# A change to a kernel

A Trainium2 kernel in raw Bass. Each change is traced through the code before it is run; then its result is given, and at the end why.

## The inputs

From the reference program:

~~~python
kernel_name = 'mk_conv_preact_d1_conv_nchw1024_r2_cbe761'
_drawn_inputs = setup_inputs
def setup_inputs(seed: int=0):
    np.random.seed(seed)
    _w = jnp.asarray
    def _rec_inputs():
        import jax
        import jax.numpy as jnp
        _gk = jax.random.key(seed)
        x = -8.268e-05 + 0.9999 * jax.random.normal(jax.random.fold_in(_gk, 1), (32, 512, 28, 28), jnp.float32)
        return x
    x = _rec_inputs()
    def _L0_conv_setup():
        import jax, jax.numpy as jnp
        import numpy as np
        GROUPS = 4
        WEIGHT_LEVELS = 16
        ACT_LEVELS = 16
        BN_EPS = 1e-05
        def ste_round(v):
            return v + jax.lax.stop_gradient(jnp.round(v) - v)
        key = jax.random.key(seed)
        k_x, k_w = jax.random.split(key)
        B, C, H, W = (32, 512, 28, 28)
        Cg = C // GROUPS
        x = jax.random.normal(k_x, (B, C, H, W), dtype=jnp.float32)
        weight = jax.random.normal(k_w, (C, Cg), dtype=jnp.float32) * 0.05
        return {'x': x, 'weight': weight, 'lW': jnp.float32(-0.15), 'uW': jnp.float32(0.15), 'lA': jnp.float32(-2.0), 'uA': jnp.float32(2.0), 'gamma': jnp.ones((C,), jnp.float32), 'beta': jnp.zeros((C,), jnp.float32), 'running_mean': jnp.zeros((C,), jnp.float32), 'running_var': jnp.ones((C,), jnp.float32)}
    _L0_conv_all = _L0_conv_setup()
    _L0_conv_in = {k: v for k, v in _L0_conv_all.items() if k in ('weight', 'lW', 'uW', 'lA', 'uA', 'gamma', 'beta', 'running_mean', 'running_var')}
    del _L0_conv_all
    return {'x': x, 'L0_conv_weight': _L0_conv_in['weight'], 'L0_conv_lW': _L0_conv_in['lW'], 'L0_conv_uW': _L0_conv_in['uW'], 'L0_conv_lA': _L0_conv_in['lA'], 'L0_conv_uA': _L0_conv_in['uA'], 'L0_conv_gamma': _L0_conv_in['gamma'], 'L0_conv_beta': _L0_conv_in['beta'], 'L0_conv_running_mean': _L0_conv_in['running_mean'], 'L0_conv_running_var': _L0_conv_in['running_var']}
def setup_inputs(seed=0):
    import zlib
    import numpy as np
    out = dict(_drawn_inputs(seed))
    spreads = {'L0_conv_gamma': (1.0, 0.2),
     'L0_conv_beta': (0.0, 0.28),
     'L0_conv_running_mean': (0.0, 0.271),
     'L0_conv_running_var': (1.0, 0.2)}
    factors = {}
    for name, (base, spread) in spreads.items():
        noise = np.random.default_rng([zlib.crc32(name.encode()), seed]).standard_normal(out[name].shape)
        drawn = base * np.exp(spread * noise) if base else spread * noise
        out[name] = jnp.asarray(drawn.astype(out[name].dtype))
    for name, factor in factors.items():
        out[name] = (out[name] * factor).astype(out[name].dtype)
    return out
~~~

## The kernel

This version passes the check below.

~~~python
from contextlib import ExitStack
import concourse.bass as bass
from concourse import mybir
ALU = mybir.AluOpType
ACT = mybir.ActivationFunctionType
AXIS = mybir.AxisListType
F32 = mybir.dt.float32
BF16 = mybir.dt.bfloat16
I16 = mybir.dt.int16
P = 128
CONV_GROUPS = 4
NORM_GROUPS = 32
NORM_EPS = 1e-5
BN_EPS = 1e-5
LEVELS = 16
TOP = float(LEVELS - 1)
RING = 12
PARTS = 3
AHEAD = 5
SINGLE = 2
HELPED = 4
ACT_STORES = 30
SETS = 3
SUBSETS = 4
DMA = 16
def fused_norm_quantised_conv(nc, x, weight, limits, channel_params, out):
    B, C, H, W = x.shape
    G = CONV_GROUPS
    HW = H * W
    HALF = HW // 2
    PER_NORM = C // NORM_GROUPS
    COUNT = HW // SUBSETS
    PAIRS = B // 2
    assert C == G * P and B % 2 == 0 and HALF <= nc.vector.BN_STATS_FMAX and HALF % 2 == 0
    x_v = x.rearrange("b (g p) h w -> b p g (h w)", p=P)
    out_v = out.rearrange("b (g p) h w -> b p g (h w)", p=P)
    def stats_on_dve(u):
        return 3 if u < 2 else 2
    def quant_on_act(n):
        return 2 if n == 0 else 3
    def affine_on_act(n):
        return 2 if n >= B - HELPED else 0
    def y_pool_until(n):
        return sum(G - affine_on_act(i) for i in range(n + 1))
    def y_act_until(n):
        return sum(affine_on_act(i) for i in range(n + 1))
    def q_act_until(n):
        return sum(quant_on_act(i) for i in range(n + 1))
    def q_pool_until(n):
        return sum(G - quant_on_act(i) for i in range(n + 1))
    def squares_until(u):
        return sum(2 * (G - stats_on_dve(i)) for i in range(u + 1))
    def squares_before(n):
        return sum(G - stats_on_dve(i // 2) for i in range(n))
    def halves_until(u):
        return sum(4 * stats_on_dve(i) for i in range(u + 1))
    def output_group(g):
        return (g + G - 1) % G
    with ExitStack() as ctx:
        def sb(name, shape, dtype):
            return ctx.enter_context(nc.sbuf_tensor(name, shape, dtype))
        def ps(name, shape, dtype):
            return ctx.enter_context(nc.psum_tensor(name, shape, dtype))
        def sem(name):
            return ctx.enter_context(nc.semaphore(name))
        images = sb("images", [P, RING, G, HW], F32)
        levels = sb("levels", [P, 2, G, HW], I16)
        codes = sb("codes", [P, 2, G, HW], BF16)
        stats = sb("stats", [P, 2, 2, G, SUBSETS, 3], F32)
        sums = sb("sums", [P, 2, 2, 2, G], F32)
        unused = sb("unused", [P, 2, HW], BF16)
        gmean = sb("gmean", [P, 2, 2, G], F32)
        dev = sb("dev", [P, 2, G, SUBSETS], F32)
        dev2 = sb("dev2", [P, 2, G, SUBSETS], F32)
        half_var = sb("half_var", [P, 2 * G], F32)
        std = sb("std", [P, 2, G], F32)
        rough = sb("rough", [P, 2, G], F32)
        newt = sb("newt", [P, 3, 2 * G], F32)
        three_halves = sb("three_halves", [P, 2 * G], F32)
        minus_half = sb("minus_half", [P, G], F32)
        norm = sb("norm", [P, 2, 2 * G], F32)
        scaled = sb("scaled", [P, 2, 2, 2 * G], F32)
        coef = sb("coef", [P, 2, 2, 2, 2 * G], F32)
        coef_mul = sb("coef_mul", [P, 2, 2], F32)
        coef_add = sb("coef_add", [P, 2, 2, 2 * G], F32)
        w_raw = sb("w_raw", [P, G, P], F32)
        w_lev = sb("w_lev", [P, G, P], I16)
        w_rest = sb("w_rest", [P, G, P], F32)
        w_t = sb("w_t", [P, PARTS, G, P], BF16)
        rows = sb("rows", [4 * G, P], F32)
        limit_row = sb("limit_row", [1, 4], F32)
        one_row = sb("one_row", [1, P], F32)
        cols = sb("cols", [P, 5, G], F32)
        bounds = cols[:, 4]
        w_rng = sb("w_rng", [P, 2], F32)
        a_rng = sb("a_rng", [P, 2], F32)
        bn = sb("bn", [P, 5, G], F32)
        floor = sb("floor", [P, G], F32)
        eps = sb("eps", [P, 2], F32)
        early = sb("early", [P, 1], F32)
        ident = sb("ident", [P, P], F32)
        avg = sb("avg", [P, P], F32)
        avg_one = sb("avg_one", [P, P], F32)
        avg_n = sb("avg_n", [P, P], F32)
        prod = ps("prod", [P, SETS, 2, 512], F32)
        mean_ps = ps("mean_ps", [P, 512], F32)
        var_ps = ps("var_ps", [P, 512], F32)
        prep_ps = prod[:, 0, 0].rearrange("p (g o) -> p g o", g=G)
        cols_ps = prod[:, 1, 0]
        first_loaded = [[sem(f"first_loaded{n}_{g}") for g in range(G)] for n in range(SINGLE)]
        x_loaded = [sem(f"x_loaded{j}") for j in range(RING)]
        stored = [sem(f"stored{j}") for j in range(RING)]
        rows_in = sem("rows_in")
        limits_in = sem("limits_in")
        weights_in = sem("weights_in")
        eps_done = sem("eps_done")
        consts_done = sem("consts_done")
        cols_turned = sem("cols_turned")
        cols_done = sem("cols_done")
        ranges_done = sem("ranges_done")
        floor_done = sem("floor_done")
        w_scaled = sem("w_scaled")
        w_turned = sem("w_turned")
        w_ready = sem("w_ready")
        prep_step = sem("prep_step")
        consts_step = sem("consts_step")
        bn_done = sem("bn_done")
        bn_summed = sem("bn_summed")
        summed = sem("summed")
        squared = sem("squared")
        mean_done = sem("mean_done")
        gmean_done = sem("gmean_done")
        dev_step = sem("dev_step")
        dev_done = sem("dev_done")
        var_done = sem("var_done")
        std_done = sem("std_done")
        rough_done = sem("rough_done")
        coef_step = sem("coef_step")
        coef_done = sem("coef_done")
        q_act = sem("q_act")
        q_pool = sem("q_pool")
        capped = sem("capped")
        multiplied = sem("multiplied")
        y_pool = sem("y_pool")
        y_act = sem("y_act")
        final = sem("final")
        block = ctx.enter_context(nc.Block())
        def wait_image(engine, n, g):
            if n < SINGLE:
                engine.wait_ge(first_loaded[n][g], DMA)
            else:
                engine.wait_ge(x_loaded[n % RING], DMA * (n // RING + (1 if n % RING >= SINGLE else 0)))
        @block.sync
        def _(sync):
            for n in range(SINGLE):
                for g in (0, G - 1, 1, 2):
                    sync.dma_start(images[:, n, g], x_v[n][:, g]).then_inc(first_loaded[n][g], DMA)
                if n == 0:
                    sync.dma_start(w_raw[:], weight.rearrange("(g o) i -> o g i", o=P)).then_inc(weights_in, DMA)
            def load(n):
                j = n % RING
                if n >= RING:
                    sync.wait_ge(stored[j], DMA * (n // RING))
                sync.dma_start(images[:, j], x_v[n]).then_inc(x_loaded[j], DMA)
            def store(n):
                sync.wait_ge(final, G * n + G)
                sync.dma_start(out_v[n], images[:, n % RING]).then_inc(stored[n % RING], DMA)
            for n in range(SINGLE, B):
                load(n)
            for n in range(ACT_STORES, B - 1):
                store(n)
            for g in range(G):
                o = output_group(g)
                sync.wait_ge(final, G * (B - 1) + g + 1)
                sync.dma_start(out_v[B - 1][:, o], images[:, (B - 1) % RING, o]).then_inc(stored[(B - 1) % RING], DMA)
            for j in range(RING):
                stores = len(range(j, B, RING)) + (G - 1 if j == (B - 1) % RING else 0)
                sync.wait_ge(stored[j], DMA * stores)
        @block.scalar
        def _(act):
            act.dma_start(rows[:], channel_params.rearrange("k (g p) -> (k g) p", p=P)).then_inc(rows_in, DMA)
            act.dma_start(limit_row[:], limits).then_inc(limits_in, DMA)
            act.wait_ge(eps_done, 1)
            nc.scalar.activation(early[:], eps[:, 0:1], ACT.Sqrt, bias=eps[:, 1:2])
            act.wait_ge(cols_turned, 1)
            nc.scalar.activation(cols[:], cols_ps[:, 0:5 * G], ACT.Identity).then_inc(cols_done, 1)
            def take_sum(n, g):
                u, j = n // 2, n % 2
                first = g == stats_on_dve(u)
                if first or n < SINGLE:
                    wait_image(act, n, g)
                if first and n:
                    act.wait_ge(squared, squares_before(n))
                if first and j == 0 and u >= 2:
                    act.wait_ge(dev_done, u - 1)
                    act.wait_ge(var_done, u - 1)
                nc.scalar.activation(unused[:, g % 2], images[:, n % RING, g], ACT.Identity, scale=1.0 / HW,
                                     accum_out=sums[:, u % 2, 0, j, g:g + 1]).then_inc(summed, 1)
            def take_squares(n, g):
                u, j = n // 2, n % 2
                act.wait_ge(summed, squares_before(n) + g - stats_on_dve(u) + 1)
                nc.scalar.activation(unused[:, g % 2], images[:, n % RING, g], ACT.Square, scale=-1.0,
                                     bias=sums[:, u % 2, 0, j, g:g + 1],
                                     accum_out=sums[:, u % 2, 1, j, g:g + 1]).then_inc(squared, 1)
            def copy_mean(u):
                act.wait_ge(mean_done, u + 1)
                if u >= 2:
                    act.wait_ge(coef_done, u - 1)
                nc.scalar.activation(gmean[:, u % 2], mean_ps[:, 0:2 * G], ACT.Identity).then_inc(gmean_done, 1)
            def deviation(u):
                act.wait_ge(var_done, u + 1)
                if u >= 1:
                    act.wait_ge(coef_done, u)
                nc.scalar.activation(half_var[:], var_ps[:, 0:2 * G], ACT.Identity, bias=eps[:, 1:2], scale=0.5)
                nc.scalar.activation(std[:], var_ps[:, 0:2 * G], ACT.Sqrt, bias=eps[:, 0:1]).then_inc(std_done, 1)
            def store(n):
                if 0 <= n < ACT_STORES:
                    act.wait_ge(final, G * n + G)
                    act.dma_start(out_v[n], images[:, n % RING]).then_inc(stored[n % RING], DMA)
            def quantise(n, g):
                u, j = n // 2, n % 2
                if g == 0 and j == 0:
                    act.wait_ge(coef_done, u + 1)
                if g == 0 and n >= 2:
                    act.wait_ge(capped, n - 1)
                nc.scalar.activation(levels[:, n % 2, g], images[:, n % RING, g], ACT.Relu,
                                     bias=coef[:, u % 2, 1, 0, G * j + g:G * j + g + 1],
                                     scale=coef[:, u % 2, 0, 0, G * j + g:G * j + g + 1]).then_inc(q_act, 1)
            def affine(n, g):
                u, j, o = n // 2, n % 2, output_group(g)
                act.wait_ge(q_act, q_act_until(n - 1) + o + 1)
                here = images[:, n % RING, o]
                nc.scalar.activation(here, here, ACT.Identity, bias=coef[:, u % 2, 1, 1, G * j + o:G * j + o + 1],
                                     scale=coef[:, u % 2, 0, 1, G * j + o:G * j + o + 1]).then_inc(y_act, 1)
            def image_sums(n):
                for g in range(stats_on_dve(n // 2), G):
                    take_sum(n, g)
            def image_squares(n):
                for g in range(stats_on_dve(n // 2), G):
                    take_squares(n, g)
            def image_stats(n):
                image_sums(n)
                image_squares(n)
            image_stats(0)
            image_stats(1)
            copy_mean(0)
            image_stats(2)
            deviation(0)
            image_stats(3)
            for g in range(quant_on_act(0)):
                quantise(0, g)
            for n in range(-1, B - 1):
                m = n + AHEAD
                if n % 2:
                    u = (n + 3) // 2
                    for g in range(quant_on_act(n + 2) if n + 2 < B else 0):
                        quantise(n + 2, g)
                        if g == 0 and u < PAIRS:
                            copy_mean(u)
                    store(n - 1)
                    if m < B:
                        image_sums(m)
                    if u < PAIRS:
                        deviation(u)
                    if m < B:
                        image_squares(m)
                    for g in range(G - affine_on_act(n + 1), G):
                        affine(n + 1, g)
                else:
                    for g in range(G - affine_on_act(n + 1), G):
                        affine(n + 1, g)
                    if m < B:
                        image_stats(m)
                    store(n - 1)
                    for g in range(quant_on_act(n + 2) if n + 2 < B else 0):
                        quantise(n + 2, g)
        @block.gpsimd
        def _(pool):
            step = [0]
            def chained(ins):
                step[0] += 1
                ins.then_inc(consts_step, 1)
                pool.wait_ge(consts_step, step[0])
            nc.gpsimd.memset(eps[:, 0:1], NORM_EPS)
            nc.gpsimd.memset(eps[:, 1:2], 0.5 * NORM_EPS).then_inc(eps_done, 1)
            nc.gpsimd.memset(three_halves[:], 1.5)
            nc.gpsimd.memset(one_row[:], 1.0)
            nc.gpsimd.memset(coef_add[:, 0, 0], 0.0)
            nc.gpsimd.memset(coef_add[:, 0, 1], 1.0)
            nc.gpsimd.memset(coef_mul[:, 0, 1:2], 1.0)
            nc.gpsimd.memset(coef_mul[:, 1, 1:2], -1.0)
            nc.gpsimd.memset(minus_half[:], -0.5)
            nc.gpsimd.memset(ident[:], 0.0)
            chained(nc.gpsimd.memset(avg_one[:], 1.0 / PER_NORM))
            nc.gpsimd.affine_select(out=ident[:], in_=ident[:], compare_op=ALU.not_equal, fill=1.0, base=0,
                                    pattern=[[-1, P]], channel_multiplier=1)
            blocks = avg_one[:].rearrange("p (b c) -> p b c", c=PER_NORM)
            chained(nc.gpsimd.affine_select(out=blocks, in_=blocks, compare_op=ALU.is_ge, fill=0.0, base=0,
                                            pattern=[[-PER_NORM, P // PER_NORM], [0, PER_NORM]], channel_multiplier=1))
            chained(nc.gpsimd.affine_select(out=blocks, in_=blocks, compare_op=ALU.is_ge, fill=0.0, base=PER_NORM - 1,
                                            pattern=[[PER_NORM, P // PER_NORM], [0, PER_NORM]], channel_multiplier=-1))
            nc.gpsimd.tensor_scalar(avg[:], avg_one[:], 1.0 / SUBSETS, None, ALU.mult)
            nc.gpsimd.tensor_scalar(avg_n[:], avg_one[:], 1.0 / HW, None, ALU.mult).then_inc(consts_done, 1)
            pool.wait_ge(cols_done, 1)
            chained(nc.gpsimd.tensor_scalar(bn[:, 0], cols[:, 3], BN_EPS, None, ALU.add))
            chained(nc.gpsimd.tensor_tensor(bn[:, 1], bn[:, 0], minus_half[:], ALU.pow))
            chained(nc.gpsimd.tensor_tensor(bn[:, 2], bn[:, 1], cols[:, 0], ALU.mult))
            nc.gpsimd.tensor_scalar(bn[:, 3], bn[:, 2], 1.0 / (TOP * TOP), None, ALU.mult)
            chained(nc.gpsimd.tensor_tensor(bn[:, 4], bn[:, 2], cols[:, 2], ALU.mult))
            nc.gpsimd.tensor_tensor(floor[:], bn[:, 4], cols[:, 1], ALU.subtract).then_inc(floor_done, 1)
            nc.gpsimd.tensor_tensor(coef_add[:, 1, 1].rearrange("p (j g) -> p j g", j=2),
                                    cols[:, 1].unsqueeze(1).to_broadcast([P, 2, G]),
                                    bn[:, 4].unsqueeze(1).to_broadcast([P, 2, G]), ALU.subtract)
            def deviations(u):
                k, par = stats_on_dve(u), u % 2
                pool.wait_ge(gmean_done, u + 1)
                if u >= 1:
                    pool.wait_ge(var_done, u)
                mean = gmean[:, par].unsqueeze(3)
                nc.gpsimd.tensor_tensor(dev[:, :, 0:k], stats[:, par, :, 0:k, :, 1],
                                        mean[:, :, 0:k].to_broadcast([P, 2, k, SUBSETS]), ALU.subtract)
                own = sums[:, par, 0].unsqueeze(3)
                nc.gpsimd.tensor_tensor(dev[:, :, k:G], own[:, :, k:G].to_broadcast([P, 2, G - k, SUBSETS]),
                                        mean[:, :, k:G].to_broadcast([P, 2, G - k, SUBSETS]),
                                        ALU.subtract).then_inc(dev_step, 1)
                pool.wait_ge(dev_step, u + 1)
                nc.gpsimd.tensor_tensor(dev2[:], dev[:], dev[:], ALU.mult).then_inc(dev_done, 1)
            LINKS = 6
            def linked(u, k, ins):
                ins.then_inc(coef_step, 1)
                pool.wait_ge(coef_step, LINKS * u + k)
            def coefficients(u):
                par = u % 2
                pool.wait_ge(rough_done, u + 1)
                if u >= 2:
                    pool.wait_ge(q_act, q_act_until(2 * u - 3))
                    if y_act_until(2 * u - 3):
                        pool.wait_ge(y_act, y_act_until(2 * u - 3))
                rough_ = rough[:].rearrange("p j g -> p (j g)")
                linked(u, 1, nc.gpsimd.tensor_tensor(newt[:, 0], rough_, rough_, ALU.mult))
                linked(u, 2, nc.gpsimd.tensor_tensor(newt[:, 1], newt[:, 0], half_var[:], ALU.mult))
                linked(u, 3, nc.gpsimd.tensor_tensor(newt[:, 2], three_halves[:], newt[:, 1], ALU.subtract))
                linked(u, 4, nc.gpsimd.tensor_tensor(norm[:, 0], newt[:, 2], rough_, ALU.mult))
                linked(u, 5, nc.gpsimd.tensor_tensor(norm[:, 1], gmean[:, par].rearrange("p j g -> p (j g)"), norm[:, 0],
                                                     ALU.mult))
                linked(u, 6, nc.gpsimd.tensor_tensor(scaled[:], norm[:].unsqueeze(2).to_broadcast([P, 2, 2, 2 * G]),
                                                     coef_mul[:].unsqueeze(3).to_broadcast([P, 2, 2, 2 * G]), ALU.mult))
                nc.gpsimd.tensor_tensor(coef[:, par], scaled[:], coef_add[:], ALU.add).then_inc(coef_done, 1)
            def affine(n, g):
                u, j, o = n // 2, n % 2, output_group(g)
                if o < quant_on_act(n):
                    pool.wait_ge(q_act, (q_act_until(n - 1) if n else 0) + o + 1)
                here = images[:, n % RING, o]
                nc.gpsimd.tensor_scalar(here, here, coef[:, u % 2, 0, 1, G * j + o:G * j + o + 1],
                                        coef[:, u % 2, 1, 1, G * j + o:G * j + o + 1], ALU.mult,
                                        ALU.add).then_inc(y_pool, 1)
            def quantise(n):
                u, j = n // 2, n % 2
                if j == 0:
                    pool.wait_ge(coef_done, u + 1)
                if n >= 2:
                    pool.wait_ge(capped, n - 1)
                for g in range(quant_on_act(n), G):
                    nc.gpsimd.tensor_scalar(levels[:, n % 2, g], images[:, n % RING, g],
                                            coef[:, u % 2, 0, 0, G * j + g:G * j + g + 1],
                                            coef[:, u % 2, 1, 0, G * j + g:G * j + g + 1], ALU.mult,
                                            ALU.add).then_inc(q_pool, 1)
            deviations(0)
            pool.wait_ge(ranges_done, 1)
            coefficients(0)
            quantise(0)
            for n in range(-1, B - 1):
                mine = G - affine_on_act(n + 1)
                if n % 2 == 0 and (n + 2) // 2 < PAIRS:
                    coefficients((n + 2) // 2)
                for g in range(mine):
                    affine(n + 1, g)
                    if n % 2 and g == 0 and (n + 3) // 2 < PAIRS:
                        deviations((n + 3) // 2)
                if n + 2 < B:
                    quantise(n + 2)
        @block.vector
        def _(dve):
            step = [0]
            def chained(ins):
                step[0] += 1
                ins.then_inc(prep_step, 1)
                dve.wait_ge(prep_step, step[0])
            def half_stats(n, g, h):
                u, j = n // 2, n % 2
                if h == 0 and (g == 0 or n < SINGLE):
                    wait_image(dve, n, g)
                if (j, g, h) == (0, 0, 0) and u >= 2:
                    dve.wait_ge(dev_done, u - 1)
                two = stats[:, u % 2, j, g, 2 * h:2 * h + 2].rearrange("p s k -> p (s k)")
                nc.vector.bn_stats(two, images[:, n % RING, g, h * HALF:(h + 1) * HALF]).then_inc(bn_done, 1)
            def sum_stats(u):
                k, par = stats_on_dve(u), u % 2
                dve.wait_ge(bn_done, halves_until(u))
                if u >= 2:
                    dve.wait_ge(var_done, u - 1)
                for what in range(2):
                    done = nc.vector.tensor_reduce(sums[:, par, what, :, 0:k], stats[:, par, :, 0:k, :, what + 1],
                                                   AXIS.X, ALU.add)
                done.then_inc(bn_summed, 1)
            def cap(n):
                dve.wait_ge(q_act, q_act_until(n))
                dve.wait_ge(q_pool, q_pool_until(n))
                nc.vector.tensor_scalar(codes[:, n % 2], levels[:, n % 2], 0.0, TOP, ALU.max, ALU.min).then_inc(capped, 1)
            def finish(n, g):
                o = output_group(g)
                k = G * n + g
                dve.wait_ge(multiplied, k + 1)
                two = images[:, n % RING, o].rearrange("p (h f) -> p h f", h=2)
                nc.vector.scalar_tensor_tensor(out=two, in0=prod[:, k % SETS, :, 0:HALF], scalar=floor[:, o:o + 1],
                                               in1=two, op0=ALU.max, op1=ALU.add).then_inc(final, 1)
            def image_stats(n):
                for g in range(stats_on_dve(n // 2)):
                    for h in range(2):
                        half_stats(n, g, h)
            def rough_rstd(u):
                dve.wait_ge(std_done, u + 1)
                nc.vector.reciprocal(rough[:], std[:]).then_inc(rough_done, 1)
            def group_stats(n, g):
                half_stats(n, g, 0)
                half_stats(n, g, 1)
            group_stats(0, 0)
            dve.wait_ge(cols_done, 1)
            nc.vector.tensor_tensor(w_rng[:, 0:1], bounds[:, 1:2], bounds[:, 0:1], ALU.subtract)
            chained(nc.vector.tensor_tensor(a_rng[:, 0:1], bounds[:, 3:4], bounds[:, 2:3], ALU.subtract))
            nc.vector.reciprocal(w_rng[:, 1:2], w_rng[:, 0:1])
            chained(nc.vector.reciprocal(a_rng[:, 1:2], a_rng[:, 0:1]))
            nc.vector.tensor_scalar(coef_mul[:, 0, 0:1], a_rng[:, 1:2], TOP, None, ALU.mult)
            nc.vector.tensor_scalar(coef_mul[:, 1, 0:1], a_rng[:, 1:2], -TOP, None, ALU.mult)
            nc.vector.tensor_scalar(coef_add[:, 1, 0], a_rng[:, 1:2].to_broadcast([P, 2 * G]), bounds[:, 2:3], -TOP,
                                    ALU.mult, ALU.mult).then_inc(ranges_done, 1)
            group_stats(0, 1)
            group_stats(0, 2)
            dve.wait_ge(weights_in, DMA)
            chained(nc.vector.tensor_scalar(w_rest[:], w_raw[:], bounds[:, 0:1], w_rng[:, 1:2], ALU.subtract, ALU.mult))
            chained(nc.vector.tensor_scalar(w_rest[:], w_rest[:], 0.0, 1.0, ALU.max, ALU.min))
            chained(nc.vector.tensor_scalar(w_lev[:], w_rest[:], TOP, None, ALU.mult))
            chained(nc.vector.tensor_scalar(w_rest[:], w_lev[:], 2.0, -TOP, ALU.mult, ALU.add))
            dve.wait_ge(floor_done, 1)
            for g in range(G):
                done = nc.vector.tensor_scalar(w_raw[:, g], w_rest[:, g], bn[:, 3, g:g + 1], None, ALU.mult)
            done.then_inc(w_scaled, 1)
            image_stats(1)
            sum_stats(0)
            dve.wait_ge(w_turned, 1)
            chained(nc.vector.tensor_copy(w_t[:, 0], prep_ps))
            chained(nc.vector.tensor_tensor(w_rest[:], prep_ps, w_t[:, 0], ALU.subtract))
            chained(nc.vector.tensor_copy(w_t[:, 1], w_rest[:]))
            nc.vector.tensor_tensor(w_t[:, 2], w_rest[:], w_t[:, 1], ALU.subtract).then_inc(w_ready, 1)
            group_stats(2, 0)
            group_stats(2, 1)
            rough_rstd(0)
            group_stats(2, 2)
            image_stats(3)
            sum_stats(1)
            cap(0)
            image_stats(4)
            for n in range(B):
                m = n + AHEAD
                finish(n, 0)
                finish(n, 1)
                if n == 0:
                    rough_rstd(1)
                if n + 1 < B:
                    cap(n + 1)
                finish(n, 2)
                if m < B:
                    half_stats(m, 0, 0)
                finish(n, 3)
                if m < B:
                    half_stats(m, 0, 1)
                    half_stats(m, 1, 0)
                    half_stats(m, 1, 1)
                    if m % 2 == 1:
                        sum_stats(m // 2)
                if n % 2 == 1 and (n + 3) // 2 < PAIRS:
                    rough_rstd((n + 3) // 2)
        @block.tensor
        def _(pe):
            pe.wait_ge(consts_done, 1)
            pe.wait_ge(rows_in, DMA)
            nc.tensor.transpose(cols_ps[:, 0:4 * G], rows[:], ident[0:4 * G, 0:4 * G])
            pe.wait_ge(limits_in, DMA)
            nc.tensor.matmul(cols_ps[:, 4 * G:5 * G], one_row[:], limit_row[:], start=True,
                             stop=True).then_inc(cols_turned, 1)
            def average_means(u):
                k, par = stats_on_dve(u), u % 2
                pe.wait_ge(bn_summed, u + 1)
                pe.wait_ge(squared, squares_until(u))
                if u >= 1:
                    pe.wait_ge(gmean_done, u)
                    pe.wait_ge(std_done, u)
                mean = mean_ps[:, 0:2 * G].rearrange("p (j g) -> p j g", g=G)
                nc.tensor.matmul(mean[:, :, 0:k], avg[:], sums[:, par, 0, :, 0:k], start=True, stop=True)
                nc.tensor.matmul(mean[:, :, k:G], avg_one[:], sums[:, par, 0, :, k:G], start=True,
                                 stop=True).then_inc(mean_done, 1)
                nc.tensor.matmul(var_ps[:, 0:2 * G], avg_n[:], sums[:, par, 1], start=True, stop=False)
            def average_deviations(u):
                pe.wait_ge(dev_done, u + 1)
                var = var_ps[:, 0:2 * G].rearrange("p (j g) -> p j g", g=G)
                for s in range(SUBSETS):
                    done = nc.tensor.matmul(var, avg[:], dev2[:, :, :, s], start=False, stop=(s == SUBSETS - 1))
                done.then_inc(var_done, 1)
            def wait_affine(n, g):
                if g < G - affine_on_act(n):
                    pe.wait_ge(y_pool, (y_pool_until(n - 1) if n else 0) + g + 1)
                else:
                    pe.wait_ge(y_act, y_act_until(n - 1) + g - (G - affine_on_act(n)) + 1)
            def multiply(n, g):
                k = G * n + g
                if g == 0:
                    pe.wait_ge(capped, n + 1)
                if k >= SETS:
                    pe.wait_ge(final, k - SETS + 1)
                for part in range(PARTS):
                    for h in range(2):
                        if (part, h) == (PARTS - 1, 1):
                            wait_affine(n, g)
                        done = nc.tensor.matmul(prod[:, k % SETS, h, 0:HALF], w_t[:, part, output_group(g)],
                                                codes[:, n % 2, g, h * HALF:(h + 1) * HALF],
                                                start=(part == 0), stop=(part == PARTS - 1))
                done.then_inc(multiplied, 1)
            pe.wait_ge(w_scaled, 1)
            for g in range(G):
                turned = nc.tensor.transpose(prep_ps[:, g], w_raw[:, g], ident[:])
            turned.then_inc(w_turned, 1)
            average_means(0)
            average_deviations(0)
            pe.wait_ge(w_ready, 1)
            for n in range(-1, B - 1):
                if n < 0:
                    average_means(1)
                    multiply(0, 0)
                    average_deviations(1)
                    multiply(0, 1)
                    multiply(0, 2)
                else:
                    if n % 2 and (n + 3) // 2 < PAIRS:
                        average_deviations((n + 3) // 2)
                    multiply(n + 1, 0)
                    multiply(n + 1, 1)
                    multiply(n + 1, 2)
                    if n % 2 == 0 and (n + 4) // 2 < PAIRS:
                        average_means((n + 4) // 2)
                multiply(n + 1, 3)
_LIMITS = ["L0_conv_lW", "L0_conv_uW", "L0_conv_lA", "L0_conv_uA"]
_CHANNEL_PARAMS = ["L0_conv_gamma", "L0_conv_beta", "L0_conv_running_mean", "L0_conv_running_var"]
def kernel(**inputs):
    import numpy as np
    import concourse.bacc as bacc
    from concourse.bass_utils import run_bass_kernel_spmd
    nc = bacc.Bacc("TRN2", target_bir_lowering=False, num_devices=1)
    arrays = {
        "in_x": np.ascontiguousarray(inputs["x"]),
        "in_weight": np.ascontiguousarray(inputs["L0_conv_weight"]),
        "in_limits": np.stack([np.asarray(inputs[n]).reshape(1) for n in _LIMITS], axis=1),
        "in_channel_params": np.stack([np.asarray(inputs[n]) for n in _CHANNEL_PARAMS]),
    }
    args = [nc.dram_tensor(n, a.shape, mybir.dt.from_np(a.dtype), kind="ExternalInput").ap() for n, a in arrays.items()]
    args.append(nc.dram_tensor("out", arrays["in_x"].shape, F32, kind="ExternalOutput").ap())
    fused_norm_quantised_conv(nc, *args)
    result = run_bass_kernel_spmd(nc, [arrays], core_ids=[0])
    return result.results[0]["out"]
~~~

## The check

Each version is built for the chip and then run in the instruction-level simulator with its race detector on. The run must end, and the outputs must be finite and agree with the reference within bounds. A version can fail by a data race, a semaphore race, a deadlock, NaN or inf, wrong values, a read of memory that it has not written, or a refusal by the build. The simulator fills memory that was never written with NaN and refuses most reads of bytes that still belong to an earlier tile.

## Change 1, to the kernel above

~~~diff
--- before.py
+++ after.py
@@ -518,12 +518,13 @@
                 if k >= SETS:
                     pe.wait_ge(final, k - SETS + 1)
                 for part in range(PARTS):
-                    for h in range(2):
-                        if (part, h) == (PARTS - 1, 1):
+                    for r, h in ((0, 0), (1, 1), (0, 1), (1, 0)):
+                        half = slice(r * P // 2, (r + 1) * P // 2)
+                        if (part, r, h) == (PARTS - 1, 1, 0):
                             wait_affine(n, g)
-                        done = nc.tensor.matmul(prod[:, k % SETS, h, 0:HALF], w_t[:, part, output_group(g)],
-                                                codes[:, n % 2, g, h * HALF:(h + 1) * HALF],
-                                                start=(part == 0), stop=(part == PARTS - 1))
+                        done = nc.tensor.matmul(prod[:, k % SETS, h, 0:HALF], w_t[half, part, output_group(g)],
+                                                codes[half, n % 2, g, h * HALF:(h + 1) * HALF],
+                                                start=(part == 0 and r == h), stop=(part == PARTS - 1 and r != h))
                 done.then_inc(multiplied, 1)
             pe.wait_ge(w_scaled, 1)
             for g in range(G):
~~~

### Trace

1. The diff has one hunk, in `multiply`.
   - The inner loop over `h` becomes four `(r, h)` pairs, and each operand is cut to a 64-partition `half` of `w_t` and `codes`.
   - `wait_affine` moves to `(PARTS - 1, 1, 0)`.
   - `start` and `stop` now depend on `r == h` and `r != h`.
   - The PSUM output `prod[:, k % SETS, h, 0:HALF]` keeps its shape. No semaphore or buffer is added.

2. Shapes. `half` is `slice(0, 64)` for r=0 and `slice(64, 128)` for r=1. The stationary operand is [64, 128] and the moving operand [64, 392]. Both start at partition 0 or both at 64, which are permitted row starts. The output is 128 partitions by 392 fp32, or 1568 bytes, inside one 2 KiB bank. The operands are legal.

3. Data readiness. Do the slices reach anything unwritten? `w_t` is written whole in all three parts before `w_ready`, and `pe.wait_ge(w_ready, 1)` precedes the loop. `codes[:, n % 2]` is written whole by `cap(n)`, and `pe.wait_ge(capped, n + 1)` stands at g=0. Both halves are covered by the old waits.

4. Accumulation flags, for k=0 (set 0, banks h0 and h1).
   - Part 0: (0,0) starts h0; (1,1) starts h1; (0,1) adds to h1; (1,0) adds to h0.
   - Part 1: four additions without start.
   - Part 2: (0,0) and (1,1) add; (0,1) stops h1; (1,0) stops h0.
   - Each bank receives one start, six products and one stop. The two K halves sum to the full contraction, so the arithmetic agrees. Each bank's first write carries the start, and no second start clears partial sums.

5. Counts. `done` is the last matmul, (2,1,0), so `multiplied` still rises once per k: 1 after k=0, 65 after k=64, 128 after k=127. `finish` waits for `k + 1`. `wait_affine` executes once, before that last matmul, so the increment still implies the affine output is present. For n=0, g=0 it waits `y_pool >= 1`; for n=31, g=2 and g=3 it takes the `y_act` branch. No new cycle arises: affine work depends on coefficients and quantisation of the same image, not on this product.

6. Bank reuse against VectorE. k=3 reuses set 0 after `final >= 1`, k=64 uses set 1 after `final >= 62`, and k=127 uses set 1 after `final >= 125`. The set's previous reader has finished in each case, so PE against VectorE remains ordered.

7. Do PE's own writes remain ordered within a bank? Formerly every matmul of the product used all 128 rows. Now r=0 and r=1 are different row tiles. The pair order gives, by bank and row tile: h0/r0, h1/r1, h1/r0, h0/r1, then the next part h0/r0.
   - (0,0) followed by (1,1): different banks, no conflict.
   - (1,1) followed by (0,1): both write bank h1, from row tiles 1 and 0.
   - (0,1) followed by (1,0): different banks.
   - (1,0) followed by the next part's (0,0): both write bank h0, from row tiles 1 and 0.

8. Does queue order separate those adjacent pairs? The Trainium skill's TensorE page says matmuls start and complete in program order, but those on distinct row groups run concurrently, with starts about 4 ns apart. Thus (0,1) may begin on row tile 0 once (0,0) has streamed, while (1,1) is still ending on row tile 1 in the same bank. In-order completion does not prevent overlap.

9. Is that overlap permitted? The skill's PSUM page states that different row tiles cannot access one bank at the same time and that software must synchronise them; it reports a collision error for exactly this pair. All 128 output partitions coincide, so all quadrants overlap. No semaphore wait on the earlier matmul lies between (1,1) and (0,1); `wait_affine` watches only `y_pool` or `y_act`. The same pattern occurs at k=64 and k=127, and first at k=0, part 0.

10. Weighing: flags, counts, coverage and operand shapes hold. The unordered same-bank accumulation by two row tiles is met at the third matmul of the first product, before any output exists. The forecast is a PSUM bank conflict reported as a race; the remaining doubt is whether the detector treats row tiles as concurrent.

Verdict before the run: it fails with a data race (chance of passing: 33 in 100).

### Result

The version failed with a data race.

~~~text
PsumBankConflict: PSUM bank conflict (core 0): PE WRITE(prod) and the earlier PE WRITE(prod) both use PSUM bank 1, partitions 0-31, and nothing orders them: the earlier instruction is PE instruction #18 and engine PE is only synchronized with PE instructions through #13. PSUM collision: two Tensor Engine matmuls from different row tiles (stationary operands at SBUF partitions 64 and 0, tiling mode 64x128) write the same PSUM bank quadrant (partitions 0-127 and 0-127) without ordering. The PE array runs different row tiles of one tiling mode concurrently; on trn2 this is NRT error 1004 (PSUM_COLLISION) at 4 or more fp32 columns per matmul and silently wrong sums at 1-2 columns.
Prior Instruction I-2091 :  PE Matmult out=[dt.float32@prod_set+512:[[3072, 128], [1, 392]]] in=[dt.bfloat16@codes_set+401800:[[6272, 64], [1, 392]], dt.bfloat16@w_t_set+98688:[[1536, 64], [1, 128]]] start_tensor_calc=True stop_tensor_calc=False tile_size=(64, 128) tile_position=(64, 0) 
Current Instruction I-2092 :  PE Matmult out=[dt.float32@prod_set+512:[[3072, 128], [1, 392]]] in=[dt.bfloat16@codes_set+392:[[6272, 64], [1, 392]], dt.bfloat16@w_t_set+384:[[1536, 64], [1, 128]]] start_tensor_calc=False stop_tensor_calc=False tile_size=(64, 128) tile_position=(0, 0) 
~~~

## Trying a fix

Steps 7 to 9 found this fault: current I-2092 is (0,1), stationary start 0, and prior I-2091, #18, is (1,1), start 64; both write bank 1 while PE is synchronized only through #13. Each pair needs a completion wait on the previous pair.

~~~diff
--- before.py
+++ after.py
@@ -142,4 +142,5 @@
         capped = sem("capped")
         multiplied = sem("multiplied")
+        paired = sem("paired")
         y_pool = sem("y_pool")
         y_act = sem("y_act")
@@ -521,4 +522,6 @@
                     for r, h in ((0, 0), (1, 1), (0, 1), (1, 0)):
                         half = slice(r * P // 2, (r + 1) * P // 2)
+                        if r == 0 and part + h > 0:
+                            pe.wait_ge(paired, (2 * PARTS - 1) * k + 2 * part + h)
                         if (part, r, h) == (PARTS - 1, 1, 0):
                             wait_affine(n, g)
@@ -526,4 +529,6 @@
                                                 codes[half, n % 2, g, h * HALF:(h + 1) * HALF],
                                                 start=(part == 0 and r == h), stop=(part == PARTS - 1 and r != h))
+                        if r == 1 and (part, h) != (PARTS - 1, 0):
+                            done.then_inc(paired, 1)
                 done.then_inc(multiplied, 1)
             pe.wait_ge(w_scaled, 1)
~~~

Five increments per product match five waits, at 5k+1 through 5k+5; every increment is waited for before the next can occur. In-order completion covers both matmuls of a pair. The sixth pair keeps its sole multiplied increment, and set reuse still follows final. The new risks are a total count of 640 and whether a completion wait on (1,1) also covers (0,0); the message's wording through #13 supports the latter. Chance of passing: 88 in 100.

The patched version passed the check.

The pass confirms that the `paired` waits remove the conflict, but the patched version was not run on a chip. The patch cures the fault: waits 5k+1 to 5k+5 separate the six pairs of a product, including the last matmul of one part from the first of the next. It keeps both row tiles and the overlap inside a pair, and gives up overlap between consecutive pairs of one product. The code shows no other place to mend.

## Why change 1 failed

The deciding rule is on the Trainium skill's PSUM page, and the message repeats it: different row tiles may not access one bank at once, and software must order them.

Before the change each matmul of the product used all 128 contraction rows, so no two of them came from different row tiles and queue order was enough.

A chip would be harmed: the page reports error 1004 for two row tiles at 4 or more fp32 columns per matmul, and these write 392.

The trace in hindsight. The forecast was right. Steps 7 to 9 decided it, and they hold: the reported pair is the second and third matmuls of the first product. The message's offsets agree: `prod` +512 is set 0, h=1, and `w_t` +384 is part 0 with `output_group(0)` = 3.

The other numbers recount correctly: six products per bank, `final >= 62` at k=64, 125 at k=127.

Step 10's doubt, whether the detector treats row tiles as concurrent, is settled: it does. The further pair of step 7, (1,0) then the next part's (0,0) in bank h0, was not reached by the failing run; the patched version orders it as well. Its pass also shows that the detector accepts the completion of a pair's second matmul as covering the first.

To carry over. When a matmul's contraction is split across row tiles, check whether any two matmuls from different row tiles of one tiling mode, adjacent in the queue or not, write the same PSUM bank and share a quadrant with no wait or explicit drain between them that covers the earlier one's completion. In-order completion on TensorE does not order them.
